# A change to a kernel

A Trainium2 kernel in Tile for eight cores. Each change is traced through the code before it is run; then its result is given, and at the end why.

## The inputs

From the reference program:

~~~python
kernel_name = 'mk_early_fusion_d1_tok_img1024_r4_d589b7'
~~~

The reference program's inputs, by name, type and shape, before any split over the cores:

~~~text
x: bfloat16 [32, 96, 96, 3]
txt: bfloat16 [32, 128, 256]
L0_tok_W: bfloat16 [256, 768]
L0_tok_b: bfloat16 [256]
L0_attn_W_Q: bfloat16 [256, 256]
L0_attn_W_K: bfloat16 [256, 256]
L0_attn_W_V: bfloat16 [256, 256]
L0_ffn_g_info: bfloat16 [12, 2, 256]
L0_ffn_W_qkv: bfloat16 [256, 768]
L0_ffn_W_proj: bfloat16 [256, 256]
L0_ffn_b_proj: bfloat16 [256]
~~~

## The kernel

This version passes the check below. Parts that the changes do not touch are left out, as marked.

~~~python
import numpy as np
import ml_dtypes
from contextlib import ExitStack
from concourse import mybir, bass
from concourse.libnrt import PhysicalAddress, get_dma_mask_from_physical, logical_to_physical_core_id
BF = mybir.dt.bfloat16
F32 = mybir.dt.float32
AF = mybir.ActivationFunctionType
ALU = mybir.AluOpType
AX = mybir.AxisListType
ET_ = mybir.EngineType
S = 164
SA = slice(100, 228)
def acol(bi):
    return slice(100, 164) if bi == 0 else slice(0, 64)
def bcol(bi):
    return slice(0, 100) if bi == 0 else slice(64, 164)
def babs(bi):
    return slice(0, 100) if bi == 0 else slice(228, 328)
def sabs(bi):
    return slice(164 * bi, 164 * bi + 164)
NA = 64
NB = 100
REG = 5
LIMIT = 120.0
def input_shard_spec():
    c8 = ("core_a", "core_b", "hbm")
    return {"x": (c8, None, None, None), "txt": (c8, None, None)}
def _consts():
    bf = ml_dtypes.bfloat16
    ident = np.eye(128, dtype=np.float32)
    maskA = np.full((128, 128), -1e30, np.float32)
    for bi in range(2):
# ... lines 34 to 54 left out
    for bi in range(2):
# ... lines 56 to 66 left out
def _rep():
    r = np.zeros((128, 4, 128), np.float32)
    for j in range(4):
        for g in range(4):
            for c in range(2):
                r[32 * j + 16 * c + g, g, 32 * j + 16 * c : 32 * j + 16 * c + 16] = 1
    return r.astype(ml_dtypes.bfloat16)
def kernel(tc, ins, outs):
    nc = tc.nc
    out = outs[0]
    V, A, G, T, SP = nc.vector, nc.scalar, nc.gpsimd, nc.tensor, nc.sync
# ... lines 78 to 80 left out
    with tc.sbuf_pool(name="sb", bufs=1) as pool, tc.sbuf_pool(name="wk", bufs=3) as wk, tc.psum_pool(name="ps", bufs=1) as pp:
        def sb(shape, dt, name):
            return pool.tile(shape, dt, name=name)
        def psm(shape, dt=F32):
            return pp.tile(shape, dt, name="jk", tag="jk", bufs=1)
# ... lines 86 to 91 left out
        txB = sb([NB, 4, 256], BF, "txB")
# ... lines 93 to 103 left out
        mv = [sb([128, 6, 2], F32, f"mv{l}") for l in range(2)]
# ... lines 105 to 110 left out
        G.affine_select(out=ident_t[:], in_=ident_t[:], pattern=[[-1, 128]], compare_op=ALU.is_equal, fill=0.0, base=0, channel_multiplier=1)
        for m, q in ((4, G), (0, A), (1, SP), (5, G), (2, A), (3, SP)):
            q.dma_start(out=xi[m // 3][24 * (m % 3) : 24 * (m % 3) + 24], in_=xv[m])
        A.dma_start(out=txB[:], in_=txt[:, 28:128, :].rearrange("b t d -> t b d"))
        for bi in range(2):
            [A, SP][bi].dma_start(out=txA[64 * bi : 64 * bi + 36], in_=ins["L0_tok_b"].rearrange("(o z k) -> o z k", o=1, z=1).broadcast_to([36, 2, 256]))
            [A, SP][bi].dma_start(out=txA[64 * bi + 36 : 64 * bi + 64], in_=txt.rearrange("(p i) t d -> i t p d", i=2)[bi, 0:28])
        G.dma_start(out=wq[:], in_=ins["L0_attn_W_Q"].rearrange("(c p) k -> p c k", p=128))
        G.dma_start(out=wk_[:], in_=ins["L0_attn_W_K"].rearrange("(c p) k -> p c k", p=128))
# ... lines 120 to 128 left out
        G.dma_start(out=gb[:], in_=ins["L0_ffn_g_info"][0, 0:1, :].broadcast_to([128, 256]))
        SP.dma_start(out=wqkv[:], in_=ins["L0_ffn_W_qkv"].rearrange("(c p) k -> p c k", p=128))
        G.dma_start(out=bp[:], in_=ins["L0_ffn_b_proj"].rearrange("(o k) -> o k", o=1).broadcast_to([128, 256]))
# ... lines 132 to 136 left out
        ident = ident_t[:]
# ... lines 138 to 152 left out
        h2B = sb([NB, 4, 256], F32, "h2B")
        lnT = sb([128, 2, 2, 2 * S], BF, "lnT")
        ln2T = sb([128, 2, 2, 356], BF, "ln2T")
        rstd = [sb([128, 6], F32, f"rstd{l}") for l in range(2)]
        def mi(l, t):
            return t if l == 0 else (3 * t if t < 2 else 3 * ((t - 2) // 2) + 1 + t % 2)
        MAN = {ET_.PE, ET_.DVE, ET_.Activation, ET_.Pool}
        def cl(t):
            return ((t, SA) if t < 2 else ((t - 2) // 2, babs(t % 2)))
        def rows(t):
            return 128 if t < 2 else NB
        GT = sb([128, 2, 2, 2 * S], BF, "GT")
# ... lines 165 to 171 left out
        WT = sb([128, 6, 256], BF, "WT")
        WQT = sb([128, 2, 256], BF, "WQT")
        WKT = sb([128, 2, 256], BF, "WKT")
        M = sb([128, 2, 256], BF, "M")
# ... lines 176 to 191 left out
        EA = [sb([128, 16, S], BF, f"EA{p}") for p in range(2)]
        EB = [sb([NB, 16, S], BF, f"EB{b}") for b in range(4)]
# ... lines 194 to 205 left out
        def dgl(z):
            return bass.AP(tensor=z.tensor, offset=z.offset, ap=[list(z.ap[0]), list(z.ap[1]), [33, 4], [16, 2]])
# ... lines 208 to 211 left out
        def h2b(t):
            return h2bA[:, t] if t < 2 else h2bB[:, t - 2]
        def bsum(t):
            return (None, t, 128) if t < 2 else (t % 2, (t - 2) // 2, NB)
# ... lines 216 to 221 left out
        H = S // 2
        def robust():
            rw = lambda shape, dt, name: wk.tile(shape, dt, name=name, bufs=1)
# ... lines 225 to 297 left out
        CY = 0.515e-3
        HOP = {"P": 0.21, "V": 0.15, "A": 0.15, "G": 0.15, "X": 0.1}
        XC = {"P": 0.55, "V": 0.8, "A": 0.55, "G": 0.85}
        NBUF = {"pm": 3, "pst": 2}
        class Ps:
            def __init__(s, tag, shape, dt=F32):
                s.tag, s.shape, s.dt, s.t = tag, shape, dt, None
            def __getitem__(s, k):
                return s.t[k]
        def op(e, fn, r=(), w=(), d=None, bonus=0.0, wt=0.9):
            if isinstance(e, str):
                e = {e: d}
            ops.append(dict(e=e, fn=fn, r=list(r), w=list(w), bonus=bonus, wt=wt, i=len(ops)))
        def vd(n, half=False):
            return 0.065 + n * (0.00052 if half else 0.00104)
        def ad(n):
            return 0.055 + n * 0.000833
        def pd(*cols):
            return sum(max(0.027, c * CY) for c in cols)
        def schedule(arrive, t0):
# ... lines 318 to 342 left out
            for o in ops:
                for x in o["deps"]:
                    succ[x].append(o["i"])
            for o in reversed(ops):
# ... lines 347 to 349 left out
            free = {"P": t0, "V": 10.4, "A": t0, "G": 13.7}
            fin, eng, order = {}, {}, []
            todo = set(range(len(ops)))
            slots = {k: [] for k in NBUF}
            while todo:
                cand = []
                for i in todo:
                    o = ops[i]
                    if any(x not in fin for x in o["deps"]):
                        continue
                    base = o["arr"]
                    if o["alloc"] is not None and o["alloc"].tag in NBUF:
                        tg = o["alloc"].tag
                        if len(slots[tg]) >= NBUF[tg]:
                            old = slots[tg][-NBUF[tg]]
                            if any(x not in fin for x in old.ops):
                                continue
                            base = max([base] + [fin[x] + HOP[eng[x][0]] for x in old.ops])
                    for e, d in o["e"].items():
                        st = base
                        for x in o["deps"]:
                            same = eng[x] == e
                            h = (0.0 if e == "P" else 0.1) if same else HOP[eng[x][0]]
                            st = max(st, fin[x] + h)
                        st = st if e == "X" else max(st, free[e])
# ... lines 375 to 379 left out
                s0 = min(c[0] for c in cand)
                best = None
                for c in cand:
                    if c[0] <= s0 + WIN:
                        key = (c[2], c[1])
                        if best is None or key < best[0]:
                            best = (key, c)
                st, en, _, i, e = best[1]
                alt = [c for c in cand if c[3] == i]
                st, en, _, i, e = min(alt, key=lambda c: c[1])
                todo.discard(i)
                fin[i], eng[i] = en, e
                if e == "X":
                    for k in free:
                        free[k] = max(free[k] + 0.45, en)
                else:
                    free[e] = en
                if ops[i]["alloc"] is not None and ops[i]["alloc"].tag in NBUF:
                    slots[ops[i]["alloc"].tag].append(ops[i]["alloc"])
                order.append((st, en, i, e))
            return order
        def replay(arrive, t0, seq):
            schedule(arrive, t0)
            free = {"P": t0, "V": 10.4, "A": t0, "G": 13.7}
            fin, eng, order = {}, {}, []
            for o in ops:
                for k in o["r"]:
# ... lines 407 to 409 left out
            for tok in seq.split():
                i, e = int(tok[:-1]), tok[-1]
                o = ops[i]
                st = o["arr"]
                if o["alloc"] is not None and o["alloc"].tag in NBUF:
                    sl = slots[o["alloc"].tag]
                    if len(sl) >= NBUF[o["alloc"].tag]:
                        st = max([st] + [fin[x] + HOP[eng[x]] for x in sl[-NBUF[o["alloc"].tag]].ops])
                    sl.append(o["alloc"])
                for x in o["deps"]:
                    st = max(st, fin[x] + ((0.0 if e == "P" else 0.1) if eng[x] == e else HOP[eng[x]]))
                d = o["e"][e]
                for k in o["r"]:
                    if isinstance(k, Ps):
                        for x in k.rd:
                            if eng[x] != e:
                                st = max(st, fin[x] + HOP[eng[x]])
                        k.rd.append(i)
                if e == "X":
                    for k in free:
                        free[k] = max(free[k], st) + XC[k]
                else:
# ... lines 432 to 434 left out
                    free[e] = st + d
                fin[i], eng[i] = st + d, e
                order.append((st, st + d, i, e))
            return order
        KROB, BS, WIN, CAP = 14, 10, 0.12, 1.0
        JUNK, NEED, DUMP = True, 9000, True
        ORDER = ""
        ARR = dict(tokW=11.9, xi0=12.92, xi1=13.13, wq=13.53, txB=14.15, wk_=14.66, txA=15.14, gb=15.05, bp=15.34, c1=15.9, wv=16.3, cf=16.73, wqkv=17.92, wps=19.1, rep=20.7)
        F_ = {}
        def big(name, shape, dt):
            F_[name] = sb(shape, dt, name)
            return F_[name]
        def wcopy(eng, o, i_):
            if eng == "A":
                A.activation(o, i_, AF.Copy)
            else:
                V.tensor_copy(out=o, in_=i_)
        def either(n, half=False):
            return {"V": vd(n, half), "A": ad(n)}
        for half in range(2):
            pt = Ps("pm", [128, 3, 2, 128], BF)
            def f(pt=pt, half=half):
                for kk in range(3):
                    for o in range(2):
                        k = half * 3 + kk
                        T.transpose(pt[:, kk, o], tokW[:, o, k * 128 : (k + 1) * 128], ident)
            op("P", lambda e, f=f: f(), ["tokW"], [pt], pd(*[128] * 6), 20)
            op({"V": 0.47, "A": 0.69}, lambda e, pt=pt, half=half: wcopy(e, WT[:, half * 3 : half * 3 + 3], pt[:].rearrange("p k o c -> p k (o c)")), [pt], [f"WT{half}"], bonus=20)
        for i in range(2):
            pt = Ps("pm", [128, 6, 72], BF)
            def f(pt=pt, i=i):
                xf = xi[i][:].rearrange("p a b -> p (a b)")
                for k in range(6):
                    T.transpose(pt[:, k], xf[:, k * 128 : (k + 1) * 128], ident[0:72, 0:72])
            op("P", lambda e, f=f: f(), [f"xi{i}"], [pt], pd(*[72] * 6), 20)
            for m_ in range(3):
                def g(e, pt=pt, i=i, m_=m_):
                    m = 3 * i + m_
                    o = xT[:].rearrange("p k (b u) -> p k b u", b=4)[:, :, :, m : m + 31 : 6]
                    wcopy(e, o, pt[:, :, 24 * m_ : 24 * m_ + 24].rearrange("p k (b n) -> p k b n", b=4))
                op("VA"[i], g, [pt], [f"xT{i}{m_}"], (0.215, 0.175)[i], 20)
        phs = []
        xks = [f"xT{i}{m}" for i in range(2) for m in range(3)]
        for p in range(2):
            ph = Ps("pst", [128, 2, 512])
            def f(e, ph=ph, p=p):
                o = ph[:, 0, 0:256]
                for k in range(6):
                    T.matmul(o, xT[:, k, 128 * p : 128 * p + 128], WT[:, k], start=k == 0, stop=False)
            op("P", f, xks + ["WT0", "WT1"], [ph, f"ph{p}"], pd(*[256] * 6), 12 - 6 * p)
            op("P", lambda e, ph=ph, p=p: T.matmul(ph[:, 0, 0:256], ident, txA[:, p], start=False, stop=True), ["txA", f"ph{p}"], [ph], pd(256), 12 - 6 * p)
            phs.append(ph)
        for w, dst, nm in ((wq, WQT, "wq"), (wk_, WKT, "wk_")):
            pt = Ps("pm", [128, 2, 2, 128], BF)
            def f(e, pt=pt, w=w):
                for d in range(2):
                    for i in range(2):
                        T.transpose(pt[:, d, i], w[:, i, d * 128 : (d + 1) * 128], ident)
            op("P", f, [nm], [pt], pd(*[128] * 4), 5)
            op(either(512, True), lambda e, pt=pt, dst=dst: wcopy(e, dst[:], pt[:].rearrange("p k o c -> p k (o c)")), [pt], [nm + "T"], bonus=5)
        pm = Ps("pm", [128, 2, 256])
        def f(e, pm=pm):
            for i in range(2):
                for d in range(2):
                    T.matmul(pm[:, i], WQT[:, d, i * 128 : (i + 1) * 128], WKT[:, d], start=d == 0, stop=d == 1)
        op("P", f, ["wqT", "wk_T"], [pm], pd(*[256] * 4), 5)
        def f(e, pm=pm):
            if e == "A":
                A.activation(M[:], pm[:], AF.Copy, scale=1.0 / 16.0)
            else:
                V.tensor_scalar(M[:], pm[:], 1.0 / 16.0, None, op0=ALU.mult)
        op(either(512), f, [pm], ["M"], bonus=5)
        def stats(l, t, src, n, key, bonus):
            st = big(f"st{l}{t}", [128, 6], F32)
            op("V", lambda e: V.bn_stats(out=st[:n], in_=src()), [key], [f"st{l}{t}"], 0.335, bonus)
            op("V", lambda e: V.bn_aggr(out=mv[l][:n, mi(l, t)], in_=st[:n]), [f"st{l}{t}"], [f"mv{l}{t}"], 0.075, bonus)
        def rstd_(l, ts, bonus):
            c = sorted(mi(l, t) for t in ts)
            assert c == list(range(c[0], c[-1] + 1))
            c = slice(c[0], c[-1] + 1)
            op("A", lambda e: A.activation(rstd[l][:, c], mv[l][:, c, 1], AF.Ln, bias=eps[:]), [f"mv{l}{t}" for t in ts], [f"rl{l}{t}" for t in ts], 0.19, bonus)
            op("A", lambda e: A.activation(rstd[l][:, c], rstd[l][:, c], AF.Exp, scale=-0.5), [f"rl{l}{t}" for t in ts], [f"rstd{l}{t}" for t in ts], 0.10, bonus)
        xns = {}
        B0_ = (11, 7)
        def normed(l, t, src, n, key, bonus, psum=False, eng="V"):
            xn = big(f"xn{l}{t}", [128, 256], BF)
            i = mi(l, t)
            deps = [key, f"mv{l}{t}", f"rstd{l}{t}"]
            if eng == "A":
                nb = big(f"nb{l}{t}", [128, 1], F32)
                op("V", lambda e: V.scalar_tensor_tensor(nb[:n], mv[l][:n, i, 0:1], -1.0, rstd[l][:n, i : i + 1], op0=ALU.mult, op1=ALU.mult), deps[1:], [f"nb{l}{t}"], 0.07, bonus)
                op("A", lambda e: A.activation(xn[:n], src(), AF.Identity, scale=rstd[l][:n, i : i + 1], bias=nb[:n]), deps + [f"nb{l}{t}"], [f"xn{l}{t}"], 0.49, bonus)
            else:
                dv = 0.45 if psum else 0.26 if l == 0 else 0.33
                op({"V": dv} if psum else {"V": dv, "G": 1.19}, lambda e: (G if e == "G" else V).tensor_scalar(xn[:n], src(), mv[l][:n, i, 0:1], rstd[l][:n, i : i + 1], op0=ALU.subtract, op1=ALU.mult), deps, [f"xn{l}{t}"], bonus=bonus)
            xns[l, t] = xn
        def flips(l, p, dst, bonus):
            ptB = Ps("pm", [128, 2, 2, 128], BF)
            def f(e):
                for b in range(2):
                    for c in range(2):
                        T.transpose(ptB[:, b, c, :NB], xns[l, 2 + 2 * p + b][:NB, c * 128 : (c + 1) * 128], ident[:NB, :NB])
            op("P", f, [f"xn{l}{2 + 2 * p}", f"xn{l}{3 + 2 * p}"], [ptB], pd(*[100] * 4), bonus, 0.6)
            def g(e):
                o = dst[:, :, p].rearrange("p c s -> p c s")
                o = bass.AP(tensor=o.tensor, offset=o.offset, ap=[list(o.ap[0]), list(o.ap[1]), [228, 2], [1, NB]])
                wcopy(e, o, ptB[:].rearrange("p b c s -> p c b s")[:, :, :, :NB])
            op(either(400, True), g, [ptB], [f"lnTB{l}{p}"], bonus=bonus)
            ptA = Ps("pm", [128, 2, 128], BF)
            def f(e):
                for c in range(2):
                    T.transpose(ptA[:, c], xns[l, p][:, c * 128 : (c + 1) * 128], ident)
            op("P", f, [f"xn{l}{p}"], [ptA], pd(128, 128), bonus)
            op(either(256, True), lambda e: wcopy(e, dst[:, :, p, SA], ptA[:]), [ptA], [f"lnTA{l}{p}"], bonus=bonus)
        for p in range(2):
            for b in range(2):
                stats(0, 2 + 2 * p + b, lambda b=b, p=p: txB[:, 2 * p + b], NB, "txB", B0_[p])
            rstd_(0, [2 + 2 * p, 3 + 2 * p], B0_[p])
        B0 = (12, 8)
        for p in range(2):
            stats(0, p, lambda p=p: phs[p][:, 0, 0:256], 128, phs[p], B0[p])
            rstd_(0, [p], B0[p])
        for p in range(2):
            for b in range(2):
                normed(0, 2 + 2 * p + b, lambda b=b, p=p: txB[:, 2 * p + b], NB, "txB", B0[p] - 2, eng="G" if p == 1 else "V")
            normed(0, p, lambda p=p: phs[p][:, 0, 0:256], 128, phs[p], B0[p], psum=True)
            op("A", lambda e, p=p: A.activation(hA[:, p], phs[p][:, 0, 0:256], AF.Copy), [phs[p]], [f"hA{p}"], ad(256), B0[p] - 5)
        for p in range(2):
            flips(0, p, lnT, B0[p])
        vA1 = big("vA1", [128, 2, 272], BF)
        vB1 = big("vB1", [NB, 4, 272], BF)
        G.memset(vA1[:, :, 256:257], 1.0)
        G.memset(vB1[:, :, 256:257], 1.0)
        w1 = {}
        for p in range(2):
            bo = B0[p]
            lk = [f"lnTA0{p}", f"lnTB0{p}"]
            for j in range(2):
                pg = Ps("pm", [128, 2 * S])
                def f(e, pg=pg, p=p, j=j):
                    for i in range(2):
                        T.matmul(pg[:], M[:, i, j * 128 : (j + 1) * 128], lnT[:, i, p], start=i == 0, stop=i == 1)
                op("P", f, lk + ["M"], [pg], pd(328, 328), bo)
                op(either(328), lambda e, pg=pg, p=p, j=j: wcopy(e, GT[:, j, p], pg[:]), [pg], [f"GT{p}{j}"], bonus=bo)
            pv = Ps("pm", [128, 2, 256])
            def f(e, pv=pv, p=p):
                for i in range(2):
                    for c in range(2):
                        T.matmul(pv[:NB, i], lnT[:, c, p, babs(i)], wv[:, c], start=c == 0, stop=c == 1)
            op("P", f, [lk[1], "wv"], [pv], pd(*[256] * 4), bo)
            op(either(512), lambda e, pv=pv, p=p: wcopy(e, vB1[:, 2 * p : 2 * p + 2, 0:256], pv[:NB]), [pv], [f"vB{p}"], bonus=bo)
            pv = Ps("pm", [128, 256])
            def f(e, pv=pv, p=p):
                for c in range(2):
                    T.matmul(pv[:], lnT[:, c, p, SA], wv[:, c], start=c == 0, stop=c == 1)
            op("P", f, [lk[0], "wv"], [pv], pd(256, 256), bo)
            op(either(256), lambda e, pv=pv, p=p: wcopy(e, vA1[:, p, 0:256], pv[:]), [pv], [f"vA{p}"], bonus=bo)
            sA, sB = Ps("pm", [128, 128]), Ps("pm", [128, 2, S])
            def f(e, sA=sA, p=p):
                T.matmul(sA[:], ident, maskA, start=True, stop=False)
                for c in range(2):
                    T.matmul(sA[:], GT[:, c, p, SA], lnT[:, c, p, SA], start=False, stop=c == 1)
            op("P", f, lk + [f"GT{p}0", f"GT{p}1", "c1"], [sA], pd(128, 128, 128), bo)
            def f(e, sB=sB, p=p):
                for bi in range(2):
                    T.matmul(sB[:NB, bi], ident[:NB, :NB], maskB[:NB, bi], start=True, stop=False)
                    for c in range(2):
                        T.matmul(sB[:NB, bi], GT[:, c, p, babs(bi)], lnT[:, c, p, sabs(bi)], start=False, stop=c == 1)
            op("P", f, lk + [f"GT{p}0", f"GT{p}1", "c1"], [sB], pd(*[164] * 6), bo)
            nmA, nmB = big(f"nmA{p}", [128, 1], F32), big(f"nmB{p}", [NB, 2], F32)
            pA, pB = big(f"pA{p}", [128, 128], BF), big(f"pB{p}", [NB, 2, S], BF)
            op("V", lambda e, nmA=nmA, sA=sA: V.tensor_reduce(out=nmA[:], in_=sA[:], axis=AX.X, op=ALU.max, negate=True), [sA], [f"nmA{p}"], 0.2, bo)
            op("A", lambda e, nmA=nmA, sA=sA, pA=pA: A.activation(pA[:], sA[:], AF.Exp, bias=nmA[:]), [sA, f"nmA{p}"], [f"pA{p}"], 0.25, bo)
            op("V", lambda e, nmB=nmB, sB=sB: V.tensor_reduce(out=nmB[:], in_=sB[:NB], axis=AX.X, op=ALU.max, negate=True), [sB], [f"nmB{p}"], 0.406, bo)
            def f(e, nmB=nmB, sB=sB, pB=pB):
                for bi in range(2):
                    A.activation(pB[:, bi], sB[:NB, bi], AF.Exp, bias=nmB[:, bi : bi + 1])
            op("A", f, [sB, f"nmB{p}"], [f"pB{p}"], 0.56, bo)
            pt = Ps("pm", [128, 428], BF)
            def f(e, pt=pt, pA=pA, pB=pB):
                T.transpose(pt[:, 0:128], pA[:], ident)
                T.transpose(pt[:, 128 : 128 + NB], pB[:].rearrange("p b s -> p (b s)")[:, SA], ident[:NB, :NB])
                for bi in range(2):
                    T.transpose(pt[:NB, 228 + NB * bi : 328 + NB * bi], pB[:, bi, bcol(bi)], ident[:NB, :NB])
            op("P", f, [f"pA{p}", f"pB{p}"], [pt], pd(128, 100, 100, 100), bo, 0.6)
            PT = big(f"PT{p}", [128, 428], BF)
            def f(e, pt=pt, PT=PT):
                wcopy(e, PT[:, 0:228], pt[:, 0:228])
                wcopy(e, PT[:NB, 228:428], pt[:NB, 228:428])
            op({"V": 0.36, "A": 0.46}, f, [pt], [f"PT{p}"], bonus=bo)
            po, poB = Ps("pm", [128, 272]), Ps("pst", [128, 2, 512])
            def f(e, po=po, PT=PT, p=p):
                T.matmul(po[:, 0:257], PT[:, 0:128], vA1[:, p, 0:257], start=True, stop=True)
            op("P", f, [f"PT{p}", f"vA{p}"], [po], pd(257), bo)
            def f(e, poB=poB, PT=PT, p=p):
                for bi in range(2):
                    T.matmul(poB[:NB, bi, 0:257], PT[64 * bi : 64 * bi + 64, 128:228], vA1[64 * bi : 64 * bi + 64, p, 0:257], start=True, stop=False)
                for bi in range(2):
                    T.matmul(poB[:NB, bi, 0:257], PT[:NB, 228 + NB * bi : 328 + NB * bi], vB1[:, 2 * p + bi, 0:257], start=False, stop=True)
            op("P", f, [f"PT{p}", f"vA{p}", f"vB{p}"], [poB], pd(257, 257, 257, 257) + 0.08, bo)
            ri = big(f"ri{p}", [128, 3], F32)
            op("V", lambda e, ri=ri, po=po: V.reciprocal(ri[:, 0:1], po[:, 256:257]), [po], [f"riA{p}"], 0.08, bo)
            op("V", lambda e, ri=ri, poB=poB: V.reciprocal(ri[:NB, 1:3], poB[:NB, :, 256]), [poB], [f"riB{p}"], 0.08, bo)
            def f(e, po=po, ri=ri, p=p):
                V.scalar_tensor_tensor(h2A[:, p], po[:, 0:256], ri[:, 0:1], hA[:, p], op0=ALU.mult, op1=ALU.add)
            op("V", f, [po, f"riA{p}", f"hA{p}"], [f"h2{p}"], 0.4, bo)
            stats(1, p, lambda p=p: h2A[:, p], 128, f"h2{p}", bo)
            for k in range(2):
                b = 2 * p + k
                def f(e, poB=poB, ri=ri, b=b, k=k):
                    V.scalar_tensor_tensor(h2B[:, b], poB[:NB, k, 0:256], ri[:NB, k + 1 : k + 2], txB[:, b], op0=ALU.mult, op1=ALU.add)
                op("V", f, [poB, f"riB{p}"], [f"h2{2 + b}"], 0.4, bo)
                stats(1, 2 + b, lambda b=b: h2B[:, b], NB, f"h2{2 + b}", bo)
            rstd_(1, [p, 2 + 2 * p, 3 + 2 * p], bo)
            normed(1, 2 + 2 * p, lambda p=p: h2B[:, 2 * p], NB, f"h2{2 + 2 * p}", bo)
            normed(1, 3 + 2 * p, lambda p=p: h2B[:, 2 * p + 1], NB, f"h2{3 + 2 * p}", bo)
            normed(1, p, lambda p=p: h2A[:, p], 128, f"h2{p}", bo)
            flips(1, p, ln2T, bo)
        op("G", lambda e: G.tensor_tensor(g2[:], gb[:], gb[:], op=ALU.mult), ["gb"], ["g2"], 0.63, 0)
        for c in range(2):
            op({"G": 0.63, "V": 0.33}, lambda e, c=c: (G if e == "G" else V).tensor_tensor(gw[:, c], wqkv[:, c, 0:256], gb[:], op=ALU.mult), ["gb", "wqkv"], [f"gw{c}"])
        op("V", lambda e: V.tensor_reduce(out=gs[:], in_=g2[:].rearrange("p (h d) -> p h d", h=16), axis=AX.X, op=ALU.add), ["g2"], ["gs"], 0.335, -20)
        op("A", lambda e: A.activation(gs[:], gs[:], AF.Ln), ["gs"], ["gsl"], 0.2, 0)
        op("A", lambda e: A.activation(gs[:], gs[:], AF.Exp, scale=-0.5), ["gsl"], ["gsr"], 0.2, 0)
        op("V", lambda e: V.tensor_reduce(out=wg[:], in_=gw[:].rearrange("p c (h d) -> p c h d", h=16), axis=AX.X, op=ALU.add), ["gw0", "gw1"], ["wg0"], 0.6, -20)
        op("G", lambda e: G.tensor_tensor(wg[:], wg[:], gs[:, None, :].broadcast_to([128, 2, 16]), op=ALU.mult), ["wg0", "gsr"], ["wg"], 0.15, 0)
        op("G", lambda e: G.tensor_copy(out=wgp[:, :, 0], in_=wg[:]), ["wg"], ["wgp0"], 0.15, 0)
        op("G", lambda e: G.tensor_tensor(wgp[:, :, 1], wg[:], wgp[:, :, 0], op=ALU.subtract), ["wg", "wgp0"], ["wgp"], 0.15, 0)
        BQ = (12, 9)
        pds_ = {}
        for p in range(2):
            lk = [f"lnTA1{p}", f"lnTB1{p}", "wqkv"]
            for j in range(2):
                for w in range(2):
                    pqt = Ps("pm", [128, 1, 512]) if w == 0 else Ps("pst", [128, 2, 512])
                    pq = lambda pqt=pqt: pqt[:, 0, 0 : 2 * S]
                    def f(e, pq=pq, p=p, w=w, j=j):
                        for c in range(2):
                            T.matmul(pq(), wqkv[:, c, 256 * w + j * 128 : 256 * w + (j + 1) * 128], ln2T[:, c, p, 0 : 2 * S], start=c == 0, stop=c == 1)
                    op("P", f, lk, [pqt], pd(328, 328), BQ[p])
                    if w == 0:
                        op(either(328), lambda e, pq=pq, p=p, j=j: wcopy(e, qT[:, j, p], pq()), [pqt], [f"qT{p}{j}"], bonus=BQ[p])
                        def f(e, pq=pq, p=p, j=j):
                            if e == "A":
                                A.activation(q2[:, j, p, 0 : 2 * S], pq(), AF.Square)
                            else:
                                V.tensor_tensor(q2[:, j, p, 0 : 2 * S], qT[:, j, p], qT[:, j, p], op=ALU.mult)
                        op({"A": ad(328), "V": 0.25}, f, [pqt, f"qT{p}{j}"], [f"q2{p}{j}"], bonus=BS + 4)
                    else:
                        for kk, sc_, nm in ((kE, ke, "kE"), (kO, ko, "kO")):
                            def f(e, pq=pq, p=p, j=j, kk=kk, sc_=sc_):
                                if e == "V":
                                    V.tensor_scalar(kk[:, j, p], pq(), sc_, None, op0=ALU.mult)
                                else:
                                    A.activation(kk[:, j, p], pq(), AF.Copy, scale=sc_)
                            op({"V": 0.44, "A": 0.45}, f, [pqt, "cf"], [f"{nm}{p}{j}"], bonus=BQ[p])
            for z, kk in enumerate((kE, kO)):
                op({"G": 1.38, "V": 0.45}, lambda e, z=z, kk=kk, p=p: (G if e == "G" else V).tensor_tensor(k2[z][:, p], kk[:, :, p], kk[:, :, p], op=ALU.mult), [f"k{'EO'[z]}{p}{j}" for j in range(2)], [f"k2{z}{p}"], bonus=2)
            ts = (p, 2 + 2 * p, 3 + 2 * p)
            for t in ts:
                pv = Ps("pm", [128, 256])
                def f(e, pv=pv, t=t):
                    n = rows(t)
                    p_, cols = cl(t)
                    for c in range(2):
                        T.matmul(pv[:n], ln2T[:, c, p_, cols], wqkv[:, c, 512:768], start=c == 0, stop=c == 1)
                op("P", f, lk, [pv], pd(256, 256) + 0.08, -8)
                op(either(256), lambda e, pv=pv, t=t: wcopy(e, (v2A[:, t] if t < 2 else v2B[:, t - 2]).rearrange("p h d -> p (h d)"), pv[: rows(t)]), [pv], [f"v2{t}"], bonus=-8)
            ps = Ps("pm", [128, 3, 48])
            pds_[p] = ps
            def f(e, ps=ps, p=p):
                for i, sl in enumerate((SA, slice(0, 128), slice(228, 356))):
                    for z in range(2):
                        for c in range(2):
                            T.matmul(ps[:, i, 0:16], ln2T[:, c, p, sl], wgp[:, c, z], start=c == 0 and z == 0, stop=c == 1 and z == 1)
                    for j in range(2):
                        T.matmul(ps[:, i, 16 + 8 * j : 24 + 8 * j], q2[:, j, p, sl], bones, start=True, stop=True)
            op("P", f, lk + ["wgp", f"q2{p}0", f"q2{p}1", "c1"], [ps], 0.5, BS, 0.1)
            def f(e, p=p, ps=ps):
                A.activation(rq[:, p], ps[:, :, 16:32], AF.Ln)
                A.activation(rq[:, p], rq[:, p], AF.Exp, scale=-0.5)
            op("A", f, [ps], [f"rq{p}"], 0.32, BS)
            op("V", lambda e, p=p, ps=ps: V.tensor_tensor(cs[:, p], ps[:, :, 0:16], rq[:, p], op=ALU.mult), [ps, f"rq{p}"], [f"cs{p}"], 0.12, BS)
            op("V", lambda e, p=p: V.tensor_reduce(out=sim[:, p], in_=cs[:, p], axis=AX.X, op=ALU.add), [f"cs{p}"], [f"sim{p}"], 0.12, BS)
        sims = ["sim0", "sim1"]
        op("V", lambda e: V.tensor_tensor(sp[:, 0], sim[:].rearrange("p a b -> p (a b)"), pen, op=ALU.add), sims + ["cf"], ["sp0"], 0.075, BS)
        op("V", lambda e: V.tensor_tensor(sp[:, 1], pen, sim[:].rearrange("p a b -> p (a b)"), op=ALU.subtract), sims + ["cf"], ["sp1"], 0.075, BS)
        op("V", lambda e: V.tensor_reduce(out=ext[:], in_=sp[:], axis=AX.X, op=ALU.max), ["sp0", "sp1"], ["ext"], 0.08, BS)
        px = Ps("pm", [2, 128])
        op("P", lambda e: T.transpose(px[:], ext[:], identf), ["ext"], [px], 0.21, BS)
        op("V", lambda e: V.tensor_reduce(out=mm[:], in_=px[:], axis=AX.X, op=ALU.max), [px], ["mm"], 0.2, BS)
        cc_ = {}
        def f(e):
            cc = stack.enter_context(tc.collective(replica_groups=[list(range(8))], shared_outs=[every[:], recvA[:], recvB[:]], sems=7))
            cc_["cc"] = cc
            inc = cc.remote_dma_broadcast_einops(every[:], mm[:], remote_sem=cc.sems[0], repeat="R p f -> S p R f")
            cc.wait_inc(cc.sems[0], inc, acquire=[every[:]])
        op("G", f, ["mm"], ["every"], 0.68, BS)
        op("V", lambda e: V.tensor_reduce(out=gm[:], in_=every[:].rearrange("p r f -> p f r"), axis=AX.X, op=ALU.max), ["every"], ["gm"], 0.08, BS)
        pb = Ps("pm", [128, 1])
        op("P", lambda e: T.matmul(pb[:], coef, gm[:], start=True, stop=True), ["gm", "cf"], [pb], 0.18, BS)
        op("V", lambda e: V.tensor_copy(out=thr[:], in_=pb[:]), [pb], ["thr"], 0.07, BS)
        op("V", lambda e: V.scalar_tensor_tensor(mk[:, :, 0], sim[:].rearrange("p a b -> p (a b)"), thr[:], regm, op0=ALU.is_gt, op1=ALU.max), ["thr"] + sims, ["mk0"], 0.13, BS)
        op("V", lambda e: V.scalar_tensor_tensor(mk[:, :, 1], sim[:].rearrange("p a b -> p (a b)"), thr[:], regm, op0=ALU.is_le, op1=ALU.max), ["thr"] + sims, ["mk1"], 0.13, BS)
        pn = Ps("pst", [128, 2, 512])
        def f(e):
            for p in range(2):
                for j in range(2):
                    r = 64 * p + 32 * j
                    T.matmul(pn[r : r + 32, 0, 0 : 2 * S], bones32, q2[:, j, p, 0 : 2 * S], start=True, stop=True)
            for z in range(2):
                for p in range(2):
                    for j in range(2):
                        r = 64 * p + 32 * j
                        T.matmul(pn[r : r + 32, 1, 0 : 2 * S], bones32, k2[z][:, p, j], start=z == 0, stop=z == 1, skip_group_check=True)
        op("P", f, ["q200", "q201", "q210", "q211", "k200", "k201", "k210", "k211"], [pn], pd(328, 328, 328), BS)
        op("V", lambda e: V.tensor_reduce(out=nrm[:], in_=pn[:, :, 0 : 2 * S], axis=AX.XY, op=ALU.max), [pn], ["nrm"], 0.75, BS - 4)
        pf = Ps("pm", [1, 128])
        op("P", lambda e: T.transpose(pf[:], nrm[:], identf), ["nrm"], [pf], 0.21, BS)
        op("V", lambda e: V.tensor_reduce(out=nrm1[:], in_=pf[:], axis=AX.X, op=ALU.max), [pf], ["nrm1"], 0.2, BS)
        op("V", lambda e: V.tensor_scalar(flag[:], nrm1[:], LIMIT, None, op0=ALU.is_gt), ["nrm1"], ["flag"], 0.07, BS)
        for t in range(6):
            op({"G": 0.62, "V": 0.33}, lambda e, t=t: (G if e == "G" else V).tensor_tensor(h2b(t), h2A[:, t] if t < 2 else h2B[:, t - 2], bp[: rows(t)], op=ALU.add), [f"h2{t}", "bp"], [f"h2b{t}"], bonus=-10)
        units = [(0, t, u) for u in range(4) for t in range(3)] + [(1, t, u) for u in range(4) for t in range(2)] + [(1, 2, u) for u in range(4)]
        def exps(lo, hi):
            for k in range(lo, hi):
                p, t, u = units[k]
                ps = Ps("pst", [128, 2, 512])
                def f(e, ps=ps, p=p, t=t, u=u):
                    j = u // 2
                    for ee in range(2):
                        kk = kE if ee == 0 else kO
                        for r in range(2):
                            rg = 32 * ((2 * u) % 4 + r)
                            if t == 0:
                                for bi in range(2):
                                    T.matmul(ps[64 * bi : 64 * bi + 64, r, ee * S : (ee + 1) * S], kk[rg : rg + 32, j, p, 100 + 64 * bi : 164 + 64 * bi], qT[rg : rg + 32, j, p, sabs(bi)], start=True, stop=True)
                            else:
                                T.matmul(ps[:NB, r, ee * S : (ee + 1) * S], kk[rg : rg + 32, j, p, babs(t - 1)], qT[rg : rg + 32, j, p, sabs(t - 1)], start=True, stop=True)
                b_ = 12 - 0.5 * k
                op("P", f, [f"qT{p}{u // 2}", f"kE{p}{u // 2}", f"kO{p}{u // 2}"], [ps], 0.2 if t else 0.3, b_, 0.3)
                def f(e, ps=ps, p=p, t=t, u=u):
                    n = 128 if t == 0 else NB
                    dst = EA[p] if t == 0 else EB[2 * p + t - 1]
                    A.activation(dst[:, 4 * u : 4 * u + 4].rearrange("p (r e) s -> p r (e s)", r=2), ps[:n, :, 0 : 2 * S], AF.Exp, scale=0.25)
                op("A", f, [ps], [f"E{p}{t}{u}"], 0.605, b_)
        KEYS = [f"E{p}{t}{u}" for p in range(2) for t in range(3) for u in range(4)]
        exps(0, 24)
        def f(e):
            bad = nc.values_load(flag[0:1, 0:1], min_val=0, max_val=1)
            with tc.If(bad != 0, preferred_fallthrough_block=False):
                robust()
        op("X", f, ["flag", "mk0", "mk1"] + [f"v2{t}" for t in range(6)], ["rob"] + [f"v2{t}" for t in range(6)] + [f"h2b{t}" for t in range(6)], 0.45, 4)
        op("V", lambda e: V.tensor_copy(out=mk4[:, :, :, 0], in_=mk[:, :, 1:2].broadcast_to([128, 6, 4])), ["mk1"], ["mk4a"], 0.08, 7)
        op("V", lambda e: V.tensor_copy(out=mk4[:, :, :, 1], in_=mk[:, :, 0:1].broadcast_to([128, 6, 4])), ["mk0"], ["mk4b"], 0.08, 7)
# ... lines 790 to 794 left out
        for bi in range(2):
            kr = slice(64 * bi, 64 * bi + 64)
            op({"V": 0.08, "G": 0.15}, lambda e, kr=kr, bi=bi: (G if e == "G" else V).tensor_copy(out=dgl(mrA[kr, bi].rearrange("p q f -> p q f")), in_=mk[kr, 0:4:3, None, :].broadcast_to([64, 2, 4, 2])), ["mk0", "mk1", "mrAo"], [f"mrA{bi}"], bonus=7)
        for p in range(2):
            op({"V": 0.08, "G": 0.15}, lambda e, p=p: (G if e == "G" else V).tensor_copy(out=dgl(mrB[:, p]), in_=mk[:NB, 3 * p + 1 : 3 * p + 3, None, :].broadcast_to([NB, 2, 4, 2])), ["mk0", "mk1", "mrBz"], [f"mrB{p}"], bonus=7)
        for p in range(2):
            op({"V": 0.27, "G": 0.8}, lambda e, p=p: (G if e == "G" else V).tensor_copy(out=mn[:, p].rearrange("p t (a c d) -> p (t a) c d", c=2, d=16), in_=mk4[:, 3 * p : 3 * p + 3].rearrange("p t j c -> p (t j) c")[:, :, :, None].broadcast_to([128, 12, 2, 16])), ["mk4a", "mk4b"], [f"mn{p}"], bonus=6 - 4 * p)
        for t in (0, 2, 3, 1, 4, 5):
            n = rows(t)
            bo = 6 if t in (0, 2, 3) else 0
            for bi in range(2) if t < 2 else (0,):
                kr = slice(64 * bi, 64 * bi + 64) if t < 2 else slice(0, NB)
                def f(e, t=t, kr=kr, bi=bi):
                    vv = v2A[kr, t] if t < 2 else v2B[:, t - 2]
                    d = vmA[2 * t + bi][kr] if t < 2 else vmB[t - 2]
                    for cls in range(2):
                        (G if e == "G" else V).tensor_scalar(d[:, :, cls], vv, mk[kr, mi(1, t), cls : cls + 1], None, op0=ALU.mult)
                op({"V": 0.4, "G": 1.79}, f, ["mk0", "mk1", f"v2{t}"] + ([f"vmz{2 * t + bi}"] if t < 2 else []), [f"vm{t}{bi}"], bonus=bo)
        def src_(b):
            p, bi = b // 2, b % 2
            return ((vmA[b][:], mrA[:, bi, p], EA[p][:]), (vmB[b][:], mrB[:, p, bi], EB[b][:]))
        for b in range(4):
            p, bi = b // 2, b % 2
            bo = 4 - 2.0 * b
            pd_ = Ps("pm", [128, S])
            for gh in range(2):
                ek = [f"E{p}{t}{u}" for t in (0, 1 + bi) for u in (2 * gh, 2 * gh + 1)]
                def f(e, pd_=pd_, b=b, gh=gh, p=p, bi=bi):
                    for t, (l, m, r) in enumerate(src_(b)):
                        for g in (2 * gh, 2 * gh + 1):
                            for j in range(4):
                                T.matmul(pd_[32 * j : 32 * j + 32], m[:, 32 * g : 32 * g + 32], r[:, 4 * g + j], start=t == 0 and g == 0, stop=False, skip_group_check=True)
                    if gh:
                        T.matmul(pd_[:, acol(bi)], mn[:, p, 0], bigA[:, 64 * bi : 64 * bi + 64], start=False, stop=True, skip_group_check=True)
                        T.matmul(pd_[:, bcol(bi)], mn[:NB, p, 1 + bi], bigB[:NB], start=False, stop=True, skip_group_check=True)
                if gh:
                    op("P", f, ek + [f"D{b}", f"mrA{bi}", f"mrB{p}", f"mn{p}", "rob", "c1"], [pd_], pd(328, 328, 164) + 0.1, bo, 0.6)
                else:
                    op("P", f, ek + [f"mrA{bi}", f"mrB{p}", "rob"], [pd_, f"D{b}"], pd(328, 328) + 0.1, bo, 0.6)
            Rf, Rb = big(f"Rf{b}", [128, S], F32), big(f"Rb{b}", [128, S], BF)
            def f(e, Rf=Rf, Rb=Rb, pd_=pd_):
                A.activation(Rf[:], pd_[:], AF.Ln)
                A.activation(Rb[:], Rf[:], AF.Exp, scale=-1.0)
            op("A", f, [pd_], [f"R{b}"], 0.57, bo + 2)
            rc = slice(acol(bi).start, acol(bi).start + REG)
            op({"V": 0.075, "G": 0.2}, lambda e, Rb=Rb, rc=rc: (G if e == "G" else V).tensor_scalar(Rb[:, rc], Rb[:, rc], 0.5, None, op0=ALU.mult), [f"R{b}"], [f"Rr{b}"], bonus=bo + 2)
            for gh in range(2):
                ek = [f"E{p}{t}{u}" for t in (0, 1 + bi) for u in (2 * gh, 2 * gh + 1)]
                po, pr = Ps("pm", [128, 2, S]), Ps("pm", [128, 2, S])
                def f(e, po=po, b=b, gh=gh):
                    for gg in range(2):
                        for t, (l, m, r) in enumerate(src_(b)):
                            for j in range(4):
                                h = 8 * gh + 4 * gg + j
                                T.matmul(po[32 * j : 32 * j + 32, gg], l[:, h].rearrange("p c d -> p (c d)"), r[:, h], start=t == 0, stop=t == 1, skip_group_check=True)
                op("P", f, ek + [f"vm{p}{bi}", f"vm{2 + b}0", "rob"], [po], pd(328, 328) + 0.1, bo, 0.6)
                def f(e, pr=pr, Rb=Rb, gh=gh):
                    for gg in range(2):
                        T.matmul(pr[:, gg], rep[:, 2 * gh + gg], Rb[:], start=True, stop=True)
                op("P", f, [f"Rr{b}", "rep"], [pr], pd(328) + 0.05, bo)
                RS = big(f"RS{b}{gh}", [128, 2, S], BF)
                op(either(328), lambda e, RS=RS, pr=pr: wcopy(e, RS[:], pr[:]), [pr], [f"RS{b}{gh}"], bonus=bo)
                op("V", lambda e, RS=RS, po=po, p=p, gh=gh, bi=bi: V.tensor_tensor(oT[:, p, 2 * gh : 2 * gh + 2, sabs(bi)], po[:], RS[:], op=ALU.mult), [po, f"RS{b}{gh}"], [f"oTr{b}{gh}"], 0.41, bo)
        def proj(rows_, lhs, keys, dst, add, t, bo, tail):
            pj = Ps("pm", [128, 256])
            for gh in range(2):
                def f(e, pj=pj, gh=gh):
                    for g in (2 * gh, 2 * gh + 1):
                        T.matmul(pj[rows_], lhs(g), wps[:, g], start=g == 0, stop=g == 3)
                op("P", f, [f"oTr{b}{gh}" for b in keys] + ["wps"], [pj], pd(256, 256) + 0.07, bo)
            op("V", lambda e, pj=pj: V.tensor_tensor(dst, pj[rows_], add(), op=ALU.add), [pj, f"h2b{t}"], [f"rc{tail}"], 0.335, bo)
            op("G", lambda e: send(*tail), [f"rc{tail}"], [f"out{tail}"], 0.1, bo)
# ... lines 867 to 902 left out
        with tc.manual_schedule(engines=MAN):
            with stack:
                jk = None
                pe = 9.3
                TICK = 3.413
                real, gap = {}, {}
                q_ = 9.3
                def spread_(d, a, b, v):
                    while b - a > 1e-9:
                        k = int(a / TICK)
                        c = min(b, (k + 1) * TICK)
                        d[k] = d.get(k, 0) + v * (c - a)
                        a = c
# ... lines 916 to 926 left out
                for st, en, i, e in order:
                    o = ops[i]
                    if e in "PX" and JUNK and st - pe > 0.02 and st > 9.4:
# ... lines 930 to 934 left out
                        if jk is None and n_:
                            jk = pp.tile([128, 512], F32, name="jk", tag="jk", bufs=1)
# ... lines 937 to 945 left out
                    if o["alloc"] is not None:
                        k = o["alloc"]
                        k.t = pp.tile(k.shape, k.dt, name=k.tag, tag=k.tag, bufs=NBUF[k.tag])
                    o["fn"](e)
~~~

## The check

Each version is built for the chip and then run in the instruction-level simulator with its race detector on. The run must end, and the outputs must be finite and agree with the reference within bounds. A version can fail by a data race, a semaphore race, a deadlock, NaN or inf, wrong values, a read of memory that it has not written, or a refusal by the build. The simulator fills memory that was never written with NaN and refuses most reads of bytes that still belong to an earlier tile. Tile gives a tile its slot at its first write; tiles of one tag take their slots in the order in which the code first writes them, while other ready work may be reordered; a deadlock over slots is found when the kernel is built.

## Change 1, to the kernel above

~~~diff
--- before.py
+++ after.py
@@ -522,8 +522,13 @@
             deps = [key, f"mv{l}{t}", f"rstd{l}{t}"]
             if eng == "A":
                 nb = big(f"nb{l}{t}", [128, 1], F32)
-                op("V", lambda e: V.scalar_tensor_tensor(nb[:n], mv[l][:n, i, 0:1], -1.0, rstd[l][:n, i : i + 1], op0=ALU.mult, op1=ALU.mult), deps[1:], [f"nb{l}{t}"], 0.07, bonus)
-                op("A", lambda e: A.activation(xn[:n], src(), AF.Identity, scale=rstd[l][:n, i : i + 1], bias=nb[:n]), deps + [f"nb{l}{t}"], [f"xn{l}{t}"], 0.49, bonus)
+                op({"V": 0.07, "G": 0.15}, lambda e: (G if e == "G" else V).tensor_scalar(nb[:n], mv[l][:n, i, 0:1], rstd[l][:n, i : i + 1], -1.0, op0=ALU.mult, op1=ALU.mult), deps[1:], [f"nb{l}{t}"], bonus=bonus)
+                def f(e):
+                    if e == "A":
+                        A.activation(xn[:n], src(), AF.Identity, scale=rstd[l][:n, i : i + 1], bias=nb[:n])
+                    else:
+                        V.tensor_scalar(xn[:n], src(), mv[l][:n, i, 0:1], rstd[l][:n, i : i + 1], op0=ALU.subtract, op1=ALU.mult)
+                op({"A": 0.35, "V": 0.45}, f, deps + [f"nb{l}{t}"], [f"xn{l}{t}"], bonus=bonus)
             else:
                 dv = 0.45 if psum else 0.26 if l == 0 else 0.33
                 op({"V": dv} if psum else {"V": dv, "G": 1.19}, lambda e: (G if e == "G" else V).tensor_scalar(xn[:n], src(), mv[l][:n, i, 0:1], rstd[l][:n, i : i + 1], op0=ALU.subtract, op1=ALU.mult), deps, [f"xn{l}{t}"], bonus=bonus)
@@ -608,46 +613,49 @@
             op("V", lambda e, nmB=nmB, sB=sB: V.tensor_reduce(out=nmB[:], in_=sB[:NB], axis=AX.X, op=ALU.max, negate=True), [sB], [f"nmB{p}"], 0.406, bo)
             def f(e, nmB=nmB, sB=sB, pB=pB):
                 for bi in range(2):
-                    A.activation(pB[:, bi], sB[:NB, bi], AF.Exp, bias=nmB[:, bi : bi + 1])
+                    A.activation(pB[:, bi], sB[:NB, bi], AF.Exp, bias=nmB[:, bi : bi + 1], accum_out=sm[:, bi : bi + 1])
+            sm = big(f"sm{p}", [NB, 2], F32)
             op("A", f, [sB, f"nmB{p}"], [f"pB{p}"], 0.56, bo)
-            pt = Ps("pm", [128, 428], BF)
-            def f(e, pt=pt, pA=pA, pB=pB):
-                T.transpose(pt[:, 0:128], pA[:], ident)
-                T.transpose(pt[:, 128 : 128 + NB], pB[:].rearrange("p b s -> p (b s)")[:, SA], ident[:NB, :NB])
+            dB = big(f"dB{p}", [NB, 2, NB], BF)
+            op("V", lambda e, sm=sm: V.reciprocal(sm[:], sm[:]), [f"pB{p}"], [f"sm{p}"], 0.08, bo)
+            for bi in range(2):
+                op({"V": 0.12, "G": 0.3}, lambda e, sm=sm, dB=dB, bi=bi: (G if e == "G" else V).tensor_scalar(dB[:, bi], ident[:NB, :NB], sm[:, bi : bi + 1], None, op0=ALU.mult), [f"sm{p}"], [f"dB{p}{bi}"], bonus=bo)
+            pt = Ps("pm", [128, 428])
+            def f(e, pt=pt, pA=pA, pB=pB, dB=dB):
+                T.matmul(pt[:, 0:128], pA[:], ident, start=True, stop=True)
                 for bi in range(2):
-                    T.transpose(pt[:NB, 228 + NB * bi : 328 + NB * bi], pB[:, bi, bcol(bi)], ident[:NB, :NB])
-            op("P", f, [f"pA{p}", f"pB{p}"], [pt], pd(128, 100, 100, 100), bo, 0.6)
+                    T.matmul(pt[64 * bi : 64 * bi + 64, 128 : 128 + NB], pB[:, bi, acol(bi)], dB[:, bi], start=True, stop=True)
+                    T.matmul(pt[:NB, 228 + NB * bi : 328 + NB * bi], pB[:, bi, bcol(bi)], dB[:, bi], start=True, stop=True)
+            op("P", f, [f"pA{p}", f"pB{p}", f"dB{p}0", f"dB{p}1"], [pt], pd(128, 100, 100, 100, 100), bo, 0.6)
             PT = big(f"PT{p}", [128, 428], BF)
             def f(e, pt=pt, PT=PT):
                 wcopy(e, PT[:, 0:228], pt[:, 0:228])
                 wcopy(e, PT[:NB, 228:428], pt[:NB, 228:428])
-            op({"V": 0.36, "A": 0.46}, f, [pt], [f"PT{p}"], bonus=bo)
+            op({"V": 0.57, "A": 0.46}, f, [pt], [f"PT{p}"], bonus=bo)
             po, poB = Ps("pm", [128, 272]), Ps("pst", [128, 2, 512])
             def f(e, po=po, PT=PT, p=p):
                 T.matmul(po[:, 0:257], PT[:, 0:128], vA1[:, p, 0:257], start=True, stop=True)
             op("P", f, [f"PT{p}", f"vA{p}"], [po], pd(257), bo)
             def f(e, poB=poB, PT=PT, p=p):
                 for bi in range(2):
-                    T.matmul(poB[:NB, bi, 0:257], PT[64 * bi : 64 * bi + 64, 128:228], vA1[64 * bi : 64 * bi + 64, p, 0:257], start=True, stop=False)
+                    T.matmul(poB[:NB, bi, 0:256], ident[:NB, :NB], txB[:, 2 * p + bi], start=True, stop=False)
                 for bi in range(2):
-                    T.matmul(poB[:NB, bi, 0:257], PT[:NB, 228 + NB * bi : 328 + NB * bi], vB1[:, 2 * p + bi, 0:257], start=False, stop=True)
-            op("P", f, [f"PT{p}", f"vA{p}", f"vB{p}"], [poB], pd(257, 257, 257, 257) + 0.08, bo)
+                    T.matmul(poB[:NB, bi, 0:256], PT[64 * bi : 64 * bi + 64, 128:228], vA1[64 * bi : 64 * bi + 64, p, 0:256], start=False, stop=False)
+                for bi in range(2):
+                    T.matmul(poB[:NB, bi, 0:256], PT[:NB, 228 + NB * bi : 328 + NB * bi], vB1[:, 2 * p + bi, 0:256], start=False, stop=True)
+            op("P", f, [f"PT{p}", f"vA{p}", f"vB{p}", "txB"], [poB], pd(*[256] * 6) + 0.08, bo)
             ri = big(f"ri{p}", [128, 3], F32)
             op("V", lambda e, ri=ri, po=po: V.reciprocal(ri[:, 0:1], po[:, 256:257]), [po], [f"riA{p}"], 0.08, bo)
-            op("V", lambda e, ri=ri, poB=poB: V.reciprocal(ri[:NB, 1:3], poB[:NB, :, 256]), [poB], [f"riB{p}"], 0.08, bo)
             def f(e, po=po, ri=ri, p=p):
                 V.scalar_tensor_tensor(h2A[:, p], po[:, 0:256], ri[:, 0:1], hA[:, p], op0=ALU.mult, op1=ALU.add)
             op("V", f, [po, f"riA{p}", f"hA{p}"], [f"h2{p}"], 0.4, bo)
             stats(1, p, lambda p=p: h2A[:, p], 128, f"h2{p}", bo)
             for k in range(2):
-                b = 2 * p + k
-                def f(e, poB=poB, ri=ri, b=b, k=k):
-                    V.scalar_tensor_tensor(h2B[:, b], poB[:NB, k, 0:256], ri[:NB, k + 1 : k + 2], txB[:, b], op0=ALU.mult, op1=ALU.add)
-                op("V", f, [poB, f"riB{p}"], [f"h2{2 + b}"], 0.4, bo)
-                stats(1, 2 + b, lambda b=b: h2B[:, b], NB, f"h2{2 + b}", bo)
+                stats(1, 2 + 2 * p + k, lambda k=k, poB=poB: poB[:NB, k, 0:256], NB, poB, bo)
             rstd_(1, [p, 2 + 2 * p, 3 + 2 * p], bo)
-            normed(1, 2 + 2 * p, lambda p=p: h2B[:, 2 * p], NB, f"h2{2 + 2 * p}", bo)
-            normed(1, 3 + 2 * p, lambda p=p: h2B[:, 2 * p + 1], NB, f"h2{3 + 2 * p}", bo)
+            for k in range(2):
+                normed(1, 2 + 2 * p + k, lambda k=k, poB=poB: poB[:NB, k, 0:256], NB, poB, bo, psum=True, eng="A")
+            op({"A": 0.48, "V": 0.6}, lambda e, p=p, poB=poB: wcopy(e, h2B[:, 2 * p : 2 * p + 2], poB[:NB, :, 0:256]), [poB], [f"h2{2 + 2 * p}", f"h2{3 + 2 * p}"], bonus=bo - 4)
             normed(1, p, lambda p=p: h2A[:, p], 128, f"h2{p}", bo)
             flips(1, p, ln2T, bo)
         op("G", lambda e: G.tensor_tensor(g2[:], gb[:], gb[:], op=ALU.mult), ["gb"], ["g2"], 0.63, 0)
~~~

### Trace

1. The diff, in order.
 - `normed`, eng "A": `nb` becomes a `tensor_scalar` on V or G, and `xn` is an activation on A or a `tensor_scalar` on V. It touches `nb`, `xn`, `mv`, `rstd`.
 - Softmax B: the Exp gains `accum_out=sm[:, bi : bi + 1]`. New tiles are `sm{p}` [100,2] F32 and `dB{p}` [100,2,100] BF, with a reciprocal and two diagonal-building ops.
 - `pt` becomes F32 [128,428] on tag "pm". Transposes become matmuls against `ident` and `dB`.
 - `PT` copy: only a duration changes.
 - `poB`: an identity matmul of `txB` starts each bank and two matmuls add to it. Column 256 and `riB` go away.
 - LayerNorm 2 for B reads `poB`; `h2B` becomes a copy of `poB`.

2. `normed`. The new `nb` is `(mv * rstd) * -1.0`, one pointer scalar and one immediate, all in SBUF, so G is legal there. The A branch gives `rstd*x - mv*rstd` and the V branch `(x-mv)*rstd`, which are equal. `f` is defined inside the function `normed`, so each call has its own `xn`, `nb`, `i` and `n`. Only V and A touch `poB`, and the Trainium skill's PSUM page keeps only GpSimd and DMA out of PSUM. This closes.

3. `pt` size: 428 fp32 is 1712 bytes, within one 2048-byte bank. "pm" already holds [128,2,256] F32 = 2048 bytes, so the tag does not grow. Each region gets one matmul with start and stop. The PSUM page says a starting matmul clears bits over bank and quadrants but not data, and nothing here adds later, so earlier regions keep their values.

4. Are the indices of `pt` the old ones? Old flat columns 100:228 of `pB` put bi=0 columns 100:164 on partitions 0 to 63 and bi=1 columns 0:64 on 64 to 127. New `acol(0)` is 100:164 into rows 0:64, and `acol(1)` is 0:64 into rows 64:128. They match. `pB.T @ diag(1/s)` scales column q by query q's reciprocal, which is the wanted normalisation. Columns 228:328 and 328:428 are written on rows 0:100, which is what the copy reads.

5. `poB`: does a second start clear the first's bits? `[128, 2, 512]` F32 puts bi=0 and bi=1 in separate 2048-byte banks. For each bank the sequence is start with `txB`, add the K=64 product, add the K=100 product. Each bank has one start, first. MATMULs start and complete in program order per the tensor-engine page. Result: `txB + P V / s`, the same as the old `h2B`. Reads use columns 0:256 only, all written. No reader of `riB` is left in the printed code.

6. Who writes `sm0` before `V.reciprocal(sm[:], sm[:])`? The lines are:
 `def f(e, nmB=nmB, sB=sB, pB=pB):`
 `A.activation(..., accum_out=sm[:, bi : bi + 1])`
 `sm = big(f"sm{p}", [NB, 2], F32)`
 The defaults bind `nmB`, `sB` and `pB`, but not `sm`. `sm` is therefore a free variable of `f`, looked up in `kernel` when `f` is called. Assigning it after the `def` is harmless only if the call reads the intended trip's value.

7. When is `f` called? `op(...)` only appends to `ops`. The call is `o["fn"](e)` in the final loop over `order`, after both trips of `for p in range(2)` have been recorded. By hand:
 - Trip p=0 records f0 and sets `sm` to sm0. The reciprocal lambda binds `sm=sm`, that is sm0. The `dB` lambdas also bind sm0.
 - Trip p=1 records f1 and sets `sm` to sm1. Its reciprocal binds sm1.
 - At execution, `sm` in both f0 and f1 is sm1, from the last printed assignment. f0 writes its row sums to sm1[:,0] and sm1[:,1], and f1 writes sm1 as well.
 - Reciprocal p=0 reads sm0, which no instruction has written.

8. Could something else fill sm0? `big` makes a fresh tile in `pool` under its own name "sm0" with bufs=1, and no memset of it appears beside the G.memset lines for `vA1` and `vB1`. A rebinding in the lines left out (867 to 902) would change where f0 writes, but a single late-bound name cannot serve both sm0 and sm1 for the two trips. The printed lines give sm0 no writer; its reciprocal is its first access, reading and writing in one instruction.

9. Does the key order rescue it? The key `pB0` orders the reciprocal after f0, but f0 wrote sm1. Ordering is not the fault; the bytes are the wrong tile's. No schedule changes that.

10. Consequences: sm0 holds the NaN fill, or whatever the simulator refuses. If it were let through, `dB0` would become NaN, then `pt`, `PT0`, `poB` and the B rows of images 0 and 1. For p=1, sm1 is written by f0 and f1, with f1's own reciprocal depending on `pB1`; if f0 is issued between f1 and that reciprocal, the values would also be wrong. That is only possible, and secondary.

11. Remaining places. SBUF growth per partition is two `dB` tiles of 400 bytes plus a few small ones, so no space sum is needed. The "pst" hold on `poB` is longer, until stats, normed and the `h2B` copy are done; none of these needs a later "pst" tile, so no cycle is seen. schedule is partly left out.

12. Weighing: the matmul rewrite, PSUM groups and normalisation algebra hold. The unbound `sm` in `f` is certain on every schedule: the p=0 reciprocal reads a tile never written. The read itself comes before any NaN in an output, so the forecast is an unwritten read, with NaN as the next name for the same event.

Verdict before the run: it reads memory that it has not written, or goes out of bounds (chance of passing: 3 in 100).

### Result

The version read memory that it had not written, or went out of bounds.

~~~text
concourse.bass_interp.WorkerFailure: Worker process crashed during simulation: 1 (exit code 1), 2 (exit code 1), 3 (exit code 1), 4 (exit code 1), 5 (exit code 1), 6 (exit code 1), 7 (exit code 1), 8 (exit code 1)
Worker 1 raised RuntimeError: Attempt to read data for sbuf tensor sm0_257 (id: 109) accessed memory that's uninitialized
(The other workers' errors are in this exception's `raised`, and on stderr.)
~~~

## Trying a fix

Steps 6 to 8 found it: the message's `sm0_257` is the `sm0` tile that step 7 leaves without a writer. `sm{p}` must exist before the Exp's `f` and be bound as its default. The other printed closures over per-trip tiles already bind theirs.

~~~diff
--- before.py
+++ after.py
@@ -612,8 +612,8 @@
             op("A", lambda e, nmA=nmA, sA=sA, pA=pA: A.activation(pA[:], sA[:], AF.Exp, bias=nmA[:]), [sA, f"nmA{p}"], [f"pA{p}"], 0.25, bo)
             op("V", lambda e, nmB=nmB, sB=sB: V.tensor_reduce(out=nmB[:], in_=sB[:NB], axis=AX.X, op=ALU.max, negate=True), [sB], [f"nmB{p}"], 0.406, bo)
-            def f(e, nmB=nmB, sB=sB, pB=pB):
+            sm = big(f"sm{p}", [NB, 2], F32)
+            def f(e, nmB=nmB, sB=sB, pB=pB, sm=sm):
                 for bi in range(2):
                     A.activation(pB[:, bi], sB[:NB, bi], AF.Exp, bias=nmB[:, bi : bi + 1], accum_out=sm[:, bi : bi + 1])
-            sm = big(f"sm{p}", [NB, 2], F32)
             op("A", f, [sB, f"nmB{p}"], [f"pB{p}"], 0.56, bo)
             dB = big(f"dB{p}", [NB, 2, NB], BF)
~~~

Each trip's Exp now fills both columns of its own `sm{p}` on all 100 rows before that trip's reciprocal, through the key `pB{p}`. No tile, byte or instruction is added. The risk is what the first fault hid: the probabilities are now rounded through a bf16 `dB` before the second LayerNorm, and a similarity close to the threshold could change its class. The longer hold on `poB` is a smaller risk. A pass is likelier. Chance of passing: 77 in 100.

The patched version passed the check.

The run confirms that the patched version builds and passes the check; it was not run on a chip. The default `sm=sm` cures the fault and gives up nothing of the change. One claim of the cause is too wide: "already bind theirs". In `flips`, `def f(e):` and `def g(e):` use `ptB` with no default; they are safe because each call of the helper has its own scope. The feared flip of a class failed nothing in this run.

## Why change 1 failed

Rule, from Python scoping: a free name in a nested function is looked up when the function is called, while a default is fixed at its `def`. Before the change the Exp's `f` used only `nmB`, `sB` and `pB` of its trip, all bound as defaults. On a chip, not run, the unwritten tile would hold whatever lay there, so `dB0` and the p=0 attention of the B rows would carry wrong values: harm, by the code.

The trace in hindsight. The forecast before the first run was right. Steps 6 and 7 decided it.

One step is false in its words. Step 2: "Only V and A touch `poB`". T writes it as well, in three loops of `T.matmul(poB[:NB, bi, ...])`; the legality conclusion for its readers stands.

Step 8's question whether something else fills the tile is settled by the message. That `sm` is not bound again in the left-out lines is not shown, but the missing writer does not turn on it. Step 10's secondary fault, both Exp ops writing one tile, is absent from the patched version. Step 11's view of slots leans partly on the left-out lines of `schedule`; the patched version, with the same `poB` use, built and passed.

To carry over. When an edit adds a tile to a closure that is recorded in a loop and called later, check that each recorded call will find its own trip's tile: either the tile is created before the `def` and bound as a default there, as its readers bind it, or it is looked up by an index bound as a default, as in `phs[p]` with `p=p`, or the closure is made inside a helper whose every call has its own scope, as in `flips`.
